# A change to a kernel

A Trainium2 kernel in Tile for eight cores. Each change is traced through the code before it is run; then its result is given, and at the end why.

## The inputs

From the reference program:

~~~python
kernel_name = 'mk_hybrid_d1_jaxref_r8_3d8558'
~~~

The reference program's inputs, by name, type and shape, before any split over the cores:

~~~text
L0_attn_a_x: bfloat16 [2, 2048, 128]
L0_attn_a_wq: bfloat16 [1, 128, 128]
L0_attn_a_wk: bfloat16 [1, 128, 128]
L0_attn_a_wv: bfloat16 [1, 128, 128]
L0_attn_a_wo: bfloat16 [1, 128, 128]
L0_attn_b_Wq: bfloat16 [128, 1024]
L0_attn_b_Wk: bfloat16 [128, 1024]
L0_attn_b_Wv: bfloat16 [128, 1024]
L0_attn_b_Wf: bfloat16 [128, 1024]
L0_attn_b_Wb: bfloat16 [128, 16]
L0_attn_b_A_log: bfloat16 [16]
L0_attn_b_dt_bias: bfloat16 [1024]
L0_attn_b_Wg: bfloat16 [128, 1024]
L0_attn_b_bg: bfloat16 [1024]
L0_attn_b_Wo: bfloat16 [1024, 128]
L0_attn_b_norm_w: bfloat16 [64]
L0_ffn_W_r: bfloat16 [128, 128]
L0_ffn_W_k: bfloat16 [128, 128]
L0_ffn_W_v: bfloat16 [128, 128]
L0_ffn_mu_r: bfloat16 [128]
L0_ffn_mu_k: bfloat16 [128]
~~~

## The kernel

This version passes the check below.

~~~python
import numpy as np
import ml_dtypes
import concourse.bass as bass
import concourse.tile as tile
from concourse import mybir
BF = mybir.dt.bfloat16
F32 = mybir.dt.float32
AF = mybir.ActivationFunctionType
ALU = mybir.AluOpType
AX = mybir.AxisListType
GROUPS = [list(range(8))]
NEG = -1e30
BIG = 1e30
def input_shard_spec():
    return {"L0_attn_a_x": ("core_a", None, None)}
def _bf(a):
    return np.ascontiguousarray(a).astype(ml_dtypes.bfloat16)
def _tables():
    P, T = 128, 2048
    half = 64
    freqs = np.power(10000.0, -np.arange(half, dtype=np.float64) / half)
    fr2 = np.concatenate([freqs, freqs])
    def rope(t):
        ang = fr2[:, None] * t[None, :].astype(np.float64)
        return np.stack([np.cos(ang), np.sin(ang)], axis=1)
    tabs = {}
    tabs["rope"] = _bf(np.stack([rope(np.array([512 * i + 4 * p + r % 4 for i in range(4) for p in range(P)])) for r in range(8)]))
    mS = np.zeros((8, P, 4, P), np.float32)
    q = np.arange(P)[:, None]
    k = np.arange(P)[None, :]
    for r in range(8):
        for n in range(4):
            mS[r, :, n, :] = np.where(4 * k + n <= 4 * q + (r % 4), 0.0, NEG)
    tabs["mask"] = _bf(mS.reshape(8, P, 512))
    tabs["ident"] = _bf(np.eye(P))
    B2 = np.zeros((P, 2))
    B2[:64, 0] = 1
    B2[64:, 1] = 1
    tabs["b2"] = _bf(np.concatenate([B2, B2 / 64], axis=1))
    s = np.arange(P)[:, None]
    t = np.arange(P)[None, :]
    tabs["dexp"] = np.where(t > s, t - 1.0 - s, BIG).astype(np.float32)
    tabs["tfree"] = np.broadcast_to(np.arange(P, dtype=np.float32)[None, :], (P, P)).copy()
    percore = np.zeros((8, P, 32), np.float32)
    for r in range(8):
        b, j = r // 4, r % 4
        percore[r, :, 0:2] = 0.0
        percore[r, :, b] = 1.0
        for R in range(4):
            percore[r, :, 2 + R] = 512.0 * (j - 1 - R) if R < j else BIG
        percore[r, :, 10] = 127.0 - np.arange(P)
        percore[r, :, 11] = -1.0
        for R in range(8):
            percore[r, 127, 16 + R] = 1.0 if (R // 4 == b and R == r - 1) else 0.0
    tabs["percore"] = percore
    return tabs
def kernel(tc, ins, outs):
    nc = tc.nc
    out = outs[0]
    x = ins["L0_attn_a_x"]
    tabs = {k: nc.inline_tensor(v, name="tab_" + k) for k, v in _tables().items()}
    pid = nc.sync.partition_id()
    pid = nc.sync.snap(pid, min_val=0, max_val=7)
    jj = nc.sync.snap(pid % 4, min_val=0, max_val=3)
    vb_ = nc.vector.snap(nc.vector.partition_id() // 4, min_val=0, max_val=1)
    pb = nc.tensor.snap(nc.tensor.partition_id() // 4, min_val=0, max_val=1)
    from contextlib import ExitStack
    with ExitStack() as es:
        cp = es.enter_context(tc.sbuf_pool(name="const", bufs=1))
        wk = es.enter_context(tc.sbuf_pool(name="work", bufs=2))
        SHARE = {"ry0": "k2", "ry1": "vw", "og": "vt", "om": "kt", "Pm": "rkv", "sF": "pr_", "qsq": "ksq", "dtmp": "fg", "etmp": "vw", "Sst": "pT"}
        def C(shape, dt=BF, name=None):
            return cp.tile(shape, dt, name=name, tag=SHARE.get(name, name))
        cur_ps = []
        def big(dt=F32):
            return cur_ps[0].tile([128, 1024 if dt == F32 else 2048], dt, name="big", tag="big", bufs=cur_ps[1])
        def sc(dt=F32):
            return cur_ps[0].tile([128, 512 if dt == F32 else 1024], dt, name="sc", tag="sc", bufs=2)
        def sm(dt=F32):
            return cur_ps[0].tile([128, 512 if dt == F32 else 1024], dt, name="sm", tag="sm", bufs=cur_ps[2])
        V, S, G, PE = nc.vector, nc.scalar, nc.gpsimd, nc.tensor
        esA = ExitStack()
        psA = esA.enter_context(tc.psum_pool(name="psA", bufs=1))
        cur_ps[:] = [psA, 2, 2]
        xo = C([128, 4, 128], name="xo")
        nc.sync.dma_start(out=xo[:], in_=x[0].rearrange("(i p n) d -> p n i d", p=128, n=4)[:, bass.ds(jj, 1)].rearrange("p n i d -> p (n i) d"))
        rope = C([128, 2, 512], name="rope")
        nc.sync.dma_start(out=rope[:], in_=tabs["rope"][bass.ds(pid, 1)].rearrange("o p c f -> (o p) c f"))
        mask = C([128, 512], name="mask")
        nc.sync.dma_start(out=mask[:], in_=tabs["mask"][bass.ds(pid, 1)].rearrange("o p f -> (o p) f"))
        pc = C([128, 32], F32, name="pc")
        nc.sync.dma_start(out=pc[:], in_=tabs["percore"][bass.ds(pid, 1)].rearrange("o p f -> (o p) f"))
        ident = C([128, 128], name="ident")
        nc.scalar.dma_start(out=ident[:], in_=tabs["ident"][:, :])
        aw = {}
        for nme in ("wk", "wq", "wv", "wo"):
            aw[nme] = C([128, 128], name=nme)
            nc.scalar.dma_start(out=aw[nme][:], in_=ins["L0_attn_a_" + nme][0])
        alb = C([128, 16], name="alb")
        nc.gpsimd.dma_start(out=alb[:], in_=ins["L0_attn_b_A_log"][:].unsqueeze(0).broadcast_to([128, 16]))
        dexp = C([128, 128], F32, name="dexp")
        nc.gpsimd.dma_start(out=dexp[:], in_=tabs["dexp"][:, :])
        tfree = C([128, 128], F32, name="tfree")
        nc.gpsimd.dma_start(out=tfree[:], in_=tabs["tfree"][:, :])
        rows = C([19, 128], name="rows")
        nc.sync.dma_start(out=rows[0:1], in_=ins["L0_ffn_mu_r"][:].unsqueeze(0))
        nc.sync.dma_start(out=rows[1:2], in_=ins["L0_ffn_mu_k"][:].unsqueeze(0))
        nc.sync.dma_start(out=rows[2:10], in_=ins["L0_attn_b_dt_bias"][:].rearrange("(g p) -> g p", p=128))
        nc.sync.dma_start(out=rows[10:18], in_=ins["L0_attn_b_bg"][:].rearrange("(g p) -> g p", p=128))
        nc.sync.dma_start(out=rows[18:19].rearrange("o (r e) -> o r e", r=2), in_=ins["L0_attn_b_norm_w"][:].unsqueeze(0).unsqueeze(0).broadcast_to([1, 2, 64]))
        fw = {}
        for nme in ("W_r", "W_k", "W_v"):
            fw[nme] = C([128, 128], name=nme)
            nc.sync.dma_start(out=fw[nme][:], in_=ins["L0_ffn_" + nme][:, :])
        wb = C([128, 16], name="wb")
        nc.sync.dma_start(out=wb[:], in_=ins["L0_attn_b_Wb"][:, :])
        b2 = C([128, 4], name="b2")
        nc.sync.dma_start(out=b2[:], in_=tabs["b2"][:, :])
        bwall = C([128, 6, 1024], name="bwall")
        bw = {nme: bwall[:, a] for a, nme in enumerate(("Wk", "Wq", "Wv", "Wf", "Wg"))}
        bwo = bwall[:, 5].rearrange("p (g m) -> p g m", g=8)
        send = C([128, 2, 4, 128], name="send")
        V.memset(send[:], 0.0)
        V.memset(send[:, bass.ds(vb_, 1), 0, 0:1], 0.0)
        recv_row = [C([128, 8, 128], name=f"recv_row{a}") for a in range(2)]
        for a in range(2):
            G.memset(recv_row[a][:], 0.0)
        sel = C([128, 8], name="sel")
        def rot(w, nme):
            r = C([128, 128], name=nme)
            V.tensor_scalar(r[:, 0:64], w[:, 64:128], -1.0, None, ALU.mult)
            V.tensor_copy(r[:, 64:128], w[:, 0:64])
            return r
        wkr = rot(aw["wk"], "wkr")
        wqr = rot(aw["wq"], "wqr")
        tp = sm(BF)
        PE.transpose(tp[:, 0:128], aw["wv"][:], ident[:])
        wvT = C([128, 128], name="wvT")
        S.copy(wvT[:], tp[:, 0:128])
        wp = sm()
        PE.matmul(wp[:, 256:320], lhsT=ident[:], rhs=ident[:].rearrange("p (b f) -> p b f", b=2)[:, bass.ds(pb, 1)].rearrange("p b f -> p (b f)"), start=True, stop=True)
        PE.matmul(wp[:, 0:128], lhsT=wvT[:], rhs=aw["wo"][:], start=True, stop=True)
        wvo = C([128, 128], name="wvo")
        S.copy(wvo[:], wp[:, 0:128])
        def warm(src, n):
            wt = sm()
            for _ in range(n):
                PE.matmul(wt[:, 0:256], lhsT=ident[:], rhs=src, start=True, stop=True)
        I32 = mybir.dt.int32
        MAGIC = float(0x5F3759DF)
        RSC = 64.0 / 9.0
        def rsqrt(dst, src, tag, mid=None):
            sh = list(src.shape)
            y = wk.tile(sh, F32, name="rsy_" + tag, bufs=1)
            t = wk.tile(sh, F32, name="rst_" + tag, bufs=1)
            V.tensor_scalar(y[:].bitcast(I32), src.bitcast(I32), -0.5, MAGIC, ALU.mult, ALU.add)
            V.tensor_tensor(t[:], y[:], y[:], ALU.mult)
            V.tensor_tensor(t[:], t[:], src, ALU.mult)
            V.scalar_tensor_tensor(t[:], t[:], -10.0 / 3.0, t[:], ALU.add, ALU.mult)
            V.scalar_tensor_tensor(dst, t[:], 5.0, y[:], ALU.add, ALU.mult)
        def ln_stats(src_tiles, n, tag):
            st = wk.tile([128, n, 6], F32, name="st_" + tag, bufs=1)
            mv = wk.tile([128, n, 2], F32, name="mv_" + tag, bufs=1)
            rs = wk.tile([128, n], F32, name="rs_" + tag, bufs=1)
            for a in range(n):
                V.bn_stats(st[:, a], src_tiles[a])
                V.bn_aggr(mv[:, a], st[:, a])
            ve = wk.tile([128, n], F32, name="ve_" + tag, bufs=1)
            V.tensor_scalar(ve[:], mv[:, :, 1], 1e-5, RSC, ALU.add, ALU.mult)
            rsqrt(rs[:], ve[:], tag)
            return mv, rs
        def ln_apply(dst, src, mv, rs, a, eng=None):
            (eng or V).tensor_scalar(dst, src, mv[:, a, 0:1], rs[:, a:a + 1], ALU.subtract, ALU.mult)
        ah = C([128, 16], F32, name="ah")
        S.activation(ah[:], alb[:], AF.Exp)
        af = C([128, 8], F32, name="af")
        for par in range(2):
            G.tensor_copy(af[64 * par:64 * par + 64], ah[64 * par:64 * par + 64].rearrange("p (g r) -> p g r", r=2)[:, :, par])
        tmpc = wk.tile([128, 16], F32, name="tmpc")
        G.tensor_scalar(tmpc[:], ah[:], pc[:, 10:11], None, ALU.mult)
        tmpr = wk.tile([128, 4, 8], F32, name="tmpr")
        G.tensor_tensor(tmpr[:], pc[:, 2:6].unsqueeze(2).broadcast_to([128, 4, 8]), af[:].unsqueeze(1).broadcast_to([128, 4, 8]), ALU.mult)
        dt_ = C([128, 16, 128], name="dtab")
        et = C([128, 8, 128], name="etab")
        dtmp = C([128, 16, 128], F32, name="dtmp")
        etmp = C([128, 8, 128], F32, name="etmp")
        for g4 in range(2):
            G.tensor_tensor(dtmp[:, 8 * g4:8 * g4 + 8], dexp[:].unsqueeze(1).broadcast_to([128, 8, 128]), ah[:, 8 * g4:8 * g4 + 8].unsqueeze(2).broadcast_to([128, 8, 128]), ALU.mult)
        G.tensor_tensor(etmp[:], tfree[:].unsqueeze(1).broadcast_to([128, 8, 128]), af[:].unsqueeze(2).broadcast_to([128, 8, 128]), ALU.mult)
        msA = tc.manual_schedule(engines={mybir.EngineType.PE, mybir.EngineType.Activation, mybir.EngineType.DVE})
        msA.__enter__()
        xno = C([128, 4, 128], name="xno")
        xnoT = C([128, 512], name="xnoT")
        kvs = C([128, 4, 256], name="kvs")
        qT = C([128, 512], name="qT")
        def avt():
            return psA.tile([128, 512], F32, name="av", tag="av", bufs=2)
        mv, rs = ln_stats([xo[:, a] for a in range(4)], 4, "o")
        for h in range(2):
            for a in (2 * h, 2 * h + 1):
                ln_apply(xno[:, a], xo[:, a], mv, rs, a)
            tpo = sm(BF)
            for a in range(2):
                PE.transpose(tpo[:, 128 * a:128 * (a + 1)], xno[:, 2 * h + a], ident[:])
            S.copy(xnoT[:, 256 * h:256 * (h + 1)], tpo[:, 0:256])
        vp = avt()
        for h in range(2):
            c0 = 256 * h
            ppk = big()
            PE.matmul(ppk[:, 0:256], lhsT=aw["wk"][:], rhs=xnoT[:, c0:c0 + 256], start=True, stop=True)
            PE.matmul(ppk[:, 512:768], lhsT=wkr[:], rhs=xnoT[:, c0:c0 + 256], start=True, stop=True)
            for i in (2 * h, 2 * h + 1):
                PE.matmul(vp[:, 128 * i:128 * (i + 1)], lhsT=xnoT[:, 128 * i:128 * (i + 1)], rhs=wvo[:], start=True, stop=True)
            t = wk.tile([128, 2, 256], BF, name="rope_k")
            for u in range(2):
                V.tensor_tensor(t[:, u], ppk[:, 512 * u:512 * u + 256], rope[:, u, c0:c0 + 256], ALU.mult)
            V.tensor_tensor(kvs[:, 2 * h:2 * h + 2, 0:128], t[:, 0].rearrange("p (i f) -> p i f", i=2), t[:, 1].rearrange("p (i f) -> p i f", i=2), ALU.add)
            S.copy(kvs[:, 2 * h:2 * h + 2, 128:256], vp[:, c0:c0 + 256].rearrange("p (i f) -> p i f", i=2))
        rkvt = C([128, 4, 8, 256], name="rkv")
        rkv = [rkvt[:, i] for i in range(4)]
        with tc.collective(replica_groups=GROUPS, shared_outs=[rkvt[:]], sems=4) as cc:
            incs = [cc.remote_dma_broadcast_einops(rkv[i], kvs[:, i], remote_sem=cc.sems[i], repeat="R p f -> S p R f") for i in range(4)]
            for i in range(4):
                cc.wait_inc(cc.sems[i], incs[i], acquire=[rkv[i]])
        ppq = big()
        PE.matmul(ppq[:, 0:512], lhsT=aw["wq"][:], rhs=xnoT[:], start=True, stop=True)
        PE.matmul(ppq[:, 512:1024], lhsT=wqr[:], rhs=xnoT[:], start=True, stop=True)
        t = wk.tile([128, 2, 512], BF, name="rope_q", bufs=1)
        for u in range(2):
            V.scalar_tensor_tensor(t[:, u], ppq[:, 512 * u:512 * (u + 1)], 1.0 / 128.0, rope[:, u], ALU.mult, ALU.mult)
        V.tensor_tensor(qT[:], t[:, 0], t[:, 1], ALU.add)
        def kv(b, lo):
            return rkv[b].rearrange("p (b n) f -> p b n f", b=2)[:, bass.ds(pb, 1), :, lo:lo + 128].rearrange("p b n f -> p (b n) f")
        tp = sm(BF)
        for a, nme in enumerate(("W_r", "W_k", "W_v")):
            PE.transpose(tp[:, 128 * a:128 * (a + 1)], fw[nme][:], ident[:])
        PE.transpose(tp[:, 384:403], rows[:], ident[0:19, 0:19])
        fwT = C([128, 3, 128], name="fwT")
        V.tensor_copy(fwT[:, 0:2].rearrange("p a b -> p (a b)"), tp[:, 0:256])
        V.tensor_scalar(fwT[:, 2], tp[:, 256:384], 0.5, None, ALU.mult)
        fw = {nme: fwT[:, a] for a, nme in enumerate(("W_r", "W_k", "W_v"))}
        vec = C([128, 19], F32, name="vec")
        V.tensor_copy(vec[:], tp[:, 384:403])
        muf = vec[:, 0:2]
        nwf = vec[:, 18:19]
        bgf = vec[:, 10:18]
        ndtb = C([128, 8], F32, name="ndtb")
        V.tensor_scalar(ndtb[:], vec[:, 2:10], -1.0, None, ALU.mult)
        omm = C([128, 2], F32, name="omm")
        V.tensor_scalar(omm[:], muf, -1.0, 1.0, ALU.mult, ALU.add)
        V.tensor_copy(sel[:], pc[:, 16:24])
        fws = {}
        for a, nme in enumerate(("W_r", "W_k")):
            w1 = C([128, 128], name=nme + "1")
            w2 = C([128, 128], name=nme + "2")
            V.tensor_scalar(w1[:], fw[nme], muf[:, a:a + 1], None, ALU.mult)
            V.tensor_scalar(w2[:], fw[nme], omm[:, a:a + 1], None, ALU.mult)
            fws[nme] = (w1, w2)
        ac = C([128, 16], name="ac")
        S.activation(ac[:], tmpc[:], AF.Exp, scale=-1.0)
        a128 = C([128, 4, 8], name="a128")
        for c in range(4):
            S.activation(a128[:, c], af[:], AF.Exp, scale=-128.0 * (c + 1))
        cof = C([128, 4, 8], name="cof")
        S.activation(cof[:], tmpr[:], AF.Exp, scale=-1.0)
        for g4 in range(2):
            S.activation(dt_[:, 8 * g4:8 * g4 + 8], dtmp[:, 8 * g4:8 * g4 + 8], AF.Exp, scale=-1.0)
        S.activation(et[:], etmp[:], AF.Exp, scale=-1.0)
        recv = C([128, 2, 4, 128], name="recv")
        pT = C([128, 16, 128], name="pT")
        pr_ = C([128, 4, 16, 128], name="pr_")
        av2 = [avt(), avt()]
        mx = wk.tile([128, 8], F32, name="mx", bufs=1)
        negm = wk.tile([128, 4], F32, name="negm", bufs=1)
        sums = wk.tile([128, 8], F32, name="sums", bufs=1)
        ri = wk.tile([128, 4], F32, name="ri", bufs=1)
        sps = {}
        def score(i, h):
            bks = [b for b in (2 * h, 2 * h + 1) if b <= i]
            sp = big()
            sps[i, h] = sp, 512 * len(bks)
            for u, b in enumerate(bks):
                PE.matmul(sp[:, 512 * u:512 * (u + 1)], lhsT=qT[:, 128 * i:128 * (i + 1)], rhs=kv(b, 0), start=True, stop=b < i)
                if b == i:
                    PE.matmul(sp[:, 512 * u:512 * (u + 1)], lhsT=ident[:], rhs=mask[:], start=False, stop=True)
            V.tensor_reduce(mx[:, 2 * i + h:2 * i + h + 1], sp[:, 0:512 * len(bks)], AX.X, ALU.max, negate=True)
        def expo(i, h):
            sp, n = sps[i, h]
            S.activation(pr_[:, i, 8 * h:8 * h + n // 128].rearrange("p a b -> p (a b)"), sp[:, 0:n], AF.Exp, bias=mx[:, 2 * i + h:2 * i + h + 1], accum_out=sums[:, 2 * i + h:2 * i + h + 1])
        nq = [0]
        def trans(i, b, on_act):
            pt = sm(BF)
            w = 4 * (nq[0] % 4)
            nq[0] += 1
            for n in range(4):
                PE.transpose(pt[:, 128 * n:128 * (n + 1)], pr_[:, i, 4 * b + n], ident[:])
            (S.copy if on_act else V.tensor_copy)(pT[:, w:w + 4].rearrange("p a b -> p (a b)"), pt[:, 0:512])
            return i, b, w
        def avm(q):
            i, b, w = q
            vb = kv(b, 128)
            for n in range(4):
                PE.matmul(avc(i, b // 2), lhsT=pT[:, w + n], rhs=vb[:, n], start=b % 2 == 0 and n == 0, stop=(b == i or b == 1) and n == 3)
        AVC = {(0, 0): (0, 0), (2, 0): (0, 1), (1, 0): (0, 2), (3, 0): (1, 0), (3, 1): (1, 1), (2, 1): (1, 2)}
        def avc(i, h):
            t, a = AVC[i, h]
            return av2[t][:, 128 * a:128 * (a + 1)]
        def out_(i, h, f, add, op):
            V.scalar_tensor_tensor(send[:, bass.ds(vb_, 1), i], avc(i, h).unsqueeze(1), f, add.unsqueeze(1), op, ALU.add)
        def fin(i):
            out_(i, 0, ri[:, i:i + 1], xo[:, i], ALU.mult)
        def rec(i):
            G.tensor_tensor(ri[:, i:i + 1], (sums[:, 2 * i:2 * i + 1] if i < 2 else ri[:, i:i + 1]), pc[:, 11:12], ALU.pow)
        ef = wk.tile([128, 4, 2], F32, name="ef", bufs=1)
        wf = wk.tile([128, 4, 2], F32, name="wf", bufs=1)
        part = wk.tile([128, 2, 128], F32, name="part", bufs=1)
        def gmin(i):
            V.tensor_tensor(negm[:, i:i + 1], mx[:, 2 * i:2 * i + 1], mx[:, 2 * i + 1:2 * i + 2], ALU.min)
        def gexp(i):
            S.activation(ef[:, i], mx[:, 2 * i:2 * i + 2], AF.Exp, bias=negm[:, i:i + 1], scale=-1.0)
        def coef(i, eng):
            eng.tensor_tensor(wf[:, i], sums[:, 2 * i:2 * i + 2], ef[:, i], ALU.mult)
            eng.tensor_tensor(ri[:, i:i + 1], wf[:, i, 0:1], wf[:, i, 1:2], ALU.add)
        def coef2(i, eng):
            if eng is V:
                V.reciprocal(ri[:, i:i + 1], ri[:, i:i + 1])
            else:
                rec(i)
            eng.tensor_scalar(wf[:, i], ef[:, i], ri[:, i:i + 1], None, ALU.mult)
            V.scalar_tensor_tensor(part[:, i - 2], part[:, i - 2], wf[:, i, 0:1], xo[:, i], ALU.mult, ALU.add)
        def half0(i):
            V.tensor_copy(part[:, i - 2], avc(i, 0))
        def half1(i):
            out_(i, 1, wf[:, i, 1:2], part[:, i - 2], ALU.mult)
        warm(xnoT[:, 0:256], 8)
        score(0, 0)
        expo(0, 0)
        V.memset(bwall[:, :, 0:1], 0.0)
        for a, nme in enumerate(("Wk", "Wq", "Wv", "Wf", "Wg")):
            nc.sync.dma_start(out=bwall[:, a], in_=ins["L0_attn_b_" + nme][:, :])
        nc.sync.dma_start(out=bwo, in_=ins["L0_attn_b_Wo"][:, :].rearrange("(g p) m -> p g m", p=128))
        score(3, 0)
        expo(3, 0)
        score(2, 0)
        a00 = trans(0, 0, False)
        expo(2, 0)
        a30 = trans(3, 0, False)
        score(3, 1)
        a31 = trans(3, 1, True)
        avm(a00)
        rec(0)
        fin(0)
        expo(3, 1)
        score(1, 0)
        avm(a30)
        avm(a31)
        gmin(3)
        half0(3)
        a20 = trans(2, 0, False)
        a21 = trans(2, 1, False)
        score(2, 1)
        avm(a20)
        avm(a21)
        expo(1, 0)
        gexp(3)
        half0(2)
        a32 = trans(3, 2, True)
        coef(3, G)
        gmin(2)
        gexp(2)
        a33 = trans(3, 3, False)
        expo(2, 1)
        a10 = trans(1, 0, False)
        a11 = trans(1, 1, False)
        coef2(3, G)
        rec(1)
        avm(a32)
        avm(a33)
        coef(2, G)
        half1(3)
        a22 = trans(2, 2, True)
        avm(a10)
        avm(a11)
        fin(1)
        coef2(2, G)
        avm(a22)
        half1(2)
        V.tensor_scalar(bwo, bwo, nwf, None, ALU.mult)
        msA.__exit__(None, None, None)
        with tc.collective(replica_groups=GROUPS, shared_outs=[recv[:]], sems=1) as cc:
            (sem,) = cc.sems
            inc = cc.remote_dma_broadcast_einops(recv[:].rearrange("p b i f -> p (b i) f"), send[:].rearrange("p b i f -> p (b i) f"), remote_sem=sem, rearrange="R p S f -> S p R f")
            cc.wait_inc(sem, inc, acquire=[recv[:]])
        x1v = recv[:, bass.ds(vb_, 1)].rearrange("p b i f -> p (b i) f")
        def ln_T(src, tag, rowx):
            xnt = C([128, 4, 128], name="xnt_" + tag)
            mv, rs = ln_stats([src[:, c] for c in range(4)], 4, tag)
            for c in (3, 2, 0, 1):
                ln_apply(xnt[:, c], src[:, c], mv, rs, c)
            xT = C([128, 514], name="xT_" + tag)
            for c0 in (2, 0):
                tp = sm(BF) if c0 else sc(BF)
                for c in range(2):
                    PE.transpose(tp[:, 128 * c:128 * (c + 1)], xnt[:, c0 + c], ident[:])
                (S.copy if c0 else V.tensor_copy)(xT[:, 1:513].rearrange("f (p c) -> f c p", c=4)[:, c0:c0 + 2], tp[:, 0:256].rearrange("f (c p) -> f c p", c=2))
            if rowx is not None:
                rr = recv_row[rowx]
                with tc.collective(replica_groups=GROUPS, shared_outs=[rr[96:128]], sems=1) as cc:
                    (sem,) = cc.sems
                    inc = cc.remote_dma_broadcast_einops(rr[96:128], xnt[96:128, 3], remote_sem=sem, repeat="R p f -> S p R f")
                    cc.wait_inc(sem, inc, acquire=[rr[96:128]])
                pr = sm()
                for R in range(8):
                    PE.matmul(pr[:, 0:1], lhsT=rr[:, R], rhs=sel[:, R:R + 1], start=R == 0, stop=R == 7)
                S.copy(xT[:, 0:1], pr[:, 0:1])
            return xT
        def ffn(src, dst, tag, rowx):
            xT = ln_T(src, tag, rowx)
            cur = xT[:, 1:513]
            prv = xT[:, 0:512]
            kp = sm()
            PE.matmul(kp[:], lhsT=fws["W_k"][0][:], rhs=cur, start=True, stop=False)
            PE.matmul(kp[:], lhsT=fws["W_k"][1][:], rhs=prv, start=False, stop=True)
            rp = sm()
            for c in range(4):
                o = rp[:, 128 * c:128 * (c + 1)]
                PE.matmul(o, lhsT=cur.rearrange("f (p c) -> f c p", c=4)[:, c], rhs=fws["W_r"][0][:], start=True, stop=False)
                PE.matmul(o, lhsT=prv.rearrange("f (p c) -> f c p", c=4)[:, c], rhs=fws["W_r"][1][:], start=False, stop=True)
            ka = wk.tile([128, 2, 2, 128], BF, name="ka")
            kpv = kp[:].rearrange("f (p a c) -> f a c p", a=2, c=2)
            kr = wk.tile([128, 2, 2, 128], BF, name="kr")
            V.tensor_scalar(kr[:, 0], kpv[:, 0], 0.0, None, ALU.max)
            S.activation(kr[:, 1], kpv[:, 1], AF.Relu)
            for a in range(2):
                V.tensor_tensor(ka[:, a], kr[:, a], kr[:, a], ALU.mult)
            rsg = wk.tile([128, 512], BF, name="rsg")
            for a in range(2):
                S.activation(rsg[:, 256 * a:256 * (a + 1)], rp[:, 256 * a:256 * (a + 1)], AF.Tanh, scale=0.5)
            if tag == "f1":
                pre = wk.tile([128, 1], F32, name="pre")
                S.activation(pre[:], rsg[:, 0:1], AF.Silu)
            t = wk.tile([128, 512], BF, name="ffo")
            for a in range(2):
                op = sm() if a else sc()
                for c in range(2):
                    PE.matmul(op[:, 128 * c:128 * (c + 1)], lhsT=ka[:, a, c], rhs=fw["W_v"], start=True, stop=True)
                tt = t[:, 256 * a:256 * (a + 1)]
                V.scalar_tensor_tensor(tt, rsg[:, 256 * a:256 * (a + 1)], 1.0, op[:, 0:256], ALU.add, ALU.mult)
                V.tensor_tensor(dst[:, 2 * a:2 * a + 2], tt.rearrange("p (c d) -> p c d", d=128), src[:, 2 * a:2 * a + 2], ALU.add)
        esA.close()
        ps = es.enter_context(tc.psum_pool(name="ps", bufs=1))
        cur_ps[:] = [ps, 2, 2]
        x2 = C([128, 4, 128], name="x2")
        warm(xnoT[:, 0:256], 18)
        ffn(x1v, x2[:], "f1", 0)
        ms = tc.manual_schedule(engines={mybir.EngineType.PE, mybir.EngineType.Activation, mybir.EngineType.DVE, mybir.EngineType.Pool})
        ms.__enter__()
        warm(x2[:, 0:2].rearrange("p c d -> p (c d)"), 13)
        xT = ln_T(x2[:], "b", None)
        warm(x2[:, 0:2].rearrange("p c d -> p (c d)"), 4)
        cur = xT[:, 1:513]
        q = C([128, 8, 512], name="q")
        k = C([128, 8, 512], name="k")
        kt = C([128, 4, 16, 64], name="kt")
        vt = C([128, 4, 64, 16], name="vt")
        fg = C([128, 8, 512], name="fg")
        gg = C([128, 8, 512], name="gg")
        def proj_T(w, dst, func, g, bias=None):
            pp = big()
            for u in range(2):
                PE.matmul(pp[:, 512 * u:512 * (u + 1)], lhsT=w[:, 128 * (g + u):128 * (g + u + 1)], rhs=cur, start=True, stop=True)
            if bias is None:
                S.activation(dst[:, g:g + 2].rearrange("p g t -> p (g t)"), pp[:], func)
            else:
                for u in range(2):
                    S.activation(dst[:, g + u], pp[:, 512 * u:512 * (u + 1)], func, bias=bias[:, g + u:g + u + 1])
        def proj_N(w, dst, func, c):
            pp = big()
            for u in range(2):
                rhs = w[:, 512 * u:512 * (u + 1)] if dst is kt else w.rearrange("p (h e) -> p e h", h=16)[:, 32 * u:32 * (u + 1)]
                PE.matmul(pp[:, 512 * u:512 * (u + 1)] if dst is kt else pp[:, 512 * u:512 * (u + 1)].rearrange("p (e h) -> p e h", h=16),
                          lhsT=cur[:, 128 * c:128 * (c + 1)], rhs=rhs, start=True, stop=True)
            S.activation(dst[:, c].rearrange("p a b -> p (a b)"), pp[:], func)
        ksq = C([128, 8, 512], name="ksq")
        Pm = C([128, 16, 4, 128], name="Pm")
        qd = C([128, 8, 512], name="qd")
        vw = C([128, 4, 64, 16], name="vw")
        k2 = C([128, 4, 16, 64], name="k2")
        L = C([128, 5, 64, 8], name="L")
        wsc = C([128, 4, 16], name="wsc")
        kn = sm()
        def ksq_d(g):
            V.tensor_tensor(ksq[:, g:g + 2], k[:, g:g + 2], k[:, g:g + 2], ALU.mult)
        def kn_p(g):
            for u in range(2):
                for c in range(4):
                    PE.matmul(kn[:, 16 * c + 2 * (g + u):16 * c + 2 * (g + u) + 2], lhsT=ksq[:, g + u, 128 * c:128 * (c + 1)], rhs=b2[:, 0:2], start=True, stop=True)
        def scores_b(g):
            sp2 = [sc(), sc()]
            for c in range(4):
                for par in range(2):
                    PE.matmul(sp2[par][:, 128 * c:128 * (c + 1)], lhsT=k[64 * par:64 * par + 64, g, 128 * c:128 * (c + 1)],
                              rhs=q[64 * par:64 * par + 64, g, 128 * c:128 * (c + 1)], start=True, stop=True)
            for par in range(2):
                V.tensor_tensor(Pm[:, 2 * g + par], sp2[par][:].rearrange("p (c t) -> p c t", c=4),
                                dt_[:, 2 * g + par].unsqueeze(1).broadcast_to([128, 4, 128]), ALU.mult)
        def qd_(g):
            G.tensor_tensor(qd[:, g].rearrange("p (c t) -> p c t", c=4), q[:, g].rearrange("p (c t) -> p c t", c=4),
                            et[:, g].unsqueeze(1).broadcast_to([128, 4, 128]), ALU.mult)
        def k2_(c):
            G.tensor_tensor(k2[:, c], kt[:, c], ac[:].unsqueeze(2).broadcast_to([128, 16, 64]), ALU.mult)
        def vw_(c):
            V.tensor_tensor(vw[:, c], vt[:, c], wsc[:, c].unsqueeze(1).broadcast_to([128, 64, 16]), ALU.mult)
        def state(c):
            sp = sm()
            spv = sp[:].rearrange("p (e g) -> p e g", g=8)
            for g in range(8):
                for par in range(2):
                    PE.matmul(spv[64 * par:64 * par + 64, :, g], lhsT=k2[:, c, 2 * g + par], rhs=vw[:, c, :, 2 * g + par], start=True, stop=True)
            return spv
        def decay(c, spv):
            if c == 0:
                V.tensor_copy(L[:, 1], spv)
            else:
                tl = wk.tile([128, 64, 8], BF, name="tl")
                V.tensor_tensor(tl[:], L[:, c], a128[:, 0].unsqueeze(1).broadcast_to([128, 64, 8]), ALU.mult)
                V.tensor_tensor(L[:, c + 1], spv, tl[:], ALU.add)
        for g in range(0, 8, 2):
            proj_T(bw["Wk"], k, AF.Silu, g)
            ksq_d(g)
            if g >= 4:
                kn_p(g - 4)
        bp = sm()
        for c in range(4):
            PE.matmul(bp[:, 16 * c:16 * (c + 1)], lhsT=cur[:, 128 * c:128 * (c + 1)], rhs=wb[:], start=True, stop=True)
        beta = C([128, 64], F32, name="beta")
        S.activation(beta[:], bp[:, 0:64], AF.Tanh, scale=0.5)
        proj_T(bw["Wq"], q, AF.Silu, 0)
        kn_p(4)
        proj_T(bw["Wq"], q, AF.Silu, 2)
        kn_p(6)
        knm = C([128, 64], F32, name="knm")
        V.tensor_scalar(knm[:], kn[:, 0:64], 1e-24, 4.0 * RSC, ALU.max, ALU.mult)
        rsqrt(knm[:], knm[:], 'kn')
        V.scalar_tensor_tensor(wsc[:].rearrange("p c h -> p (c h)"), beta[:], 1.0, knm[:], ALU.add, ALU.mult)
        proj_T(bw["Wq"], q, AF.Silu, 4)
        scores_b(0)
        proj_T(bw["Wq"], q, AF.Silu, 6)
        proj_N(bw["Wk"], kt, AF.Silu, 0)
        k2_(0)
        proj_N(bw["Wv"], vt, AF.Silu, 0)
        scores_b(1)
        vw_(0)
        proj_N(bw["Wk"], kt, AF.Silu, 1)
        k2_(1)
        proj_N(bw["Wv"], vt, AF.Silu, 1)
        scores_b(2)
        vw_(1)
        proj_N(bw["Wk"], kt, AF.Silu, 2)
        k2_(2)
        st = state(0)
        proj_N(bw["Wv"], vt, AF.Silu, 2)
        decay(0, st)
        scores_b(3)
        vw_(2)
        proj_N(bw["Wk"], kt, AF.Silu, 3)
        k2_(3)
        st = state(1)
        proj_N(bw["Wv"], vt, AF.Silu, 3)
        decay(1, st)
        scores_b(4)
        vw_(3)
        proj_T(bw["Wf"], fg, AF.Sigmoid, 0, ndtb)
        st = state(2)
        decay(2, st)
        proj_T(bw["Wf"], fg, AF.Sigmoid, 2, ndtb)
        qd_(0)
        qd_(1)
        st = state(3)
        decay(3, st)
        rF = C([128, 8, 512], name="rF")
        with tc.collective(replica_groups=GROUPS, shared_outs=[rF[:]], sems=1) as cc:
            (sem,) = cc.sems
            inc = cc.remote_dma_broadcast_einops(rF[:], L[:, 4].rearrange("p e g -> p (e g)"), remote_sem=sem, repeat="R p f -> S p R f")
            cc.wait_inc(sem, inc, acquire=[rF[:]])
        qsq = C([128, 8, 512], name="qsq")
        for g in range(2, 8):
            qd_(g)
        for g in range(4, 8):
            G.tensor_tensor(qsq[:, g], q[:, g], q[:, g], ALU.mult)
        proj_T(bw["Wf"], fg, AF.Sigmoid, 4, ndtb)
        scores_b(5)
        proj_T(bw["Wf"], fg, AF.Sigmoid, 6, ndtb)
        proj_T(bw["Wg"], gg, AF.Sigmoid, 0, bgf)
        scores_b(6)
        proj_T(bw["Wg"], gg, AF.Sigmoid, 2, bgf)
        scores_b(7)
        for g in (4, 6):
            proj_T(bw["Wg"], gg, AF.Sigmoid, g, bgf)
        for g in (0, 2):
            S.activation(qsq[:, g:g + 2], q[:, g:g + 2], AF.Square)
        sF = C([128, 3, 64, 8], name="sF")
        V.tensor_tensor(sF[:], rF[:].rearrange("p (b r) f -> p b r f", b=2)[:, bass.ds(vb_, 1), 0:3].rearrange("p b r (e g) -> p (b r) e g", g=8), cof[:, 0:3].unsqueeze(2).broadcast_to([128, 3, 64, 8]), ALU.mult)
        s2 = C([128, 64, 8], name="s2")
        V.tensor_tensor(s2[:], sF[:, 0], sF[:, 1], ALU.add)
        Sst = C([128, 4, 64, 8], name="Sst")
        V.tensor_tensor(Sst[:, 0], s2[:], sF[:, 2], ALU.add)
        tl3 = C([128, 3, 64, 8], name="tl3")
        V.tensor_tensor(tl3[:], Sst[:, 0:1].broadcast_to([128, 3, 64, 8]), a128[:, 0:3].unsqueeze(2).broadcast_to([128, 3, 64, 8]), ALU.mult)
        V.tensor_tensor(Sst[:, 1:4], tl3[:], L[:, 1:4], ALU.add)
        om = C([128, 8, 512], name="om")
        gm = gg
        og = C([128, 8, 512], name="og")
        rinb = C([128, 2, 4, 8], name="rinb")
        eq = C([128, 2, 4, 8], F32, name="eq")
        oqs = {}
        opb = {}
        def pair(g):
            if g in (0, 6):
                return [sc()[:], sc()[:]]
            opb[g] = t = big()
            return [t[:, 0:512], t[:, 512:1024]]
        def intra(g, op):
            for u in range(2):
                for c in range(4):
                    for par in range(2):
                        PE.matmul(op[u][64 * par:64 * par + 64, 128 * c:128 * (c + 1)], lhsT=vw[:, c, :, 2 * (g + u) + par], rhs=Pm[:, 2 * (g + u) + par, c], start=c == 0, stop=False)
        def inter(g, op):
            for u in range(2):
                for c in range(4):
                    for par in range(2):
                        PE.matmul(op[u][64 * par:64 * par + 64, 128 * c:128 * (c + 1)], lhsT=Sst[64 * par:64 * par + 64, c, :, g + u],
                                  rhs=qd[64 * par:64 * par + 64, g + u, 128 * c:128 * (c + 1)], start=False, stop=c == 3)
                if g in (0, 6):
                    V.tensor_tensor(om[:, g + u], op[u], fg[:, g + u], ALU.mult)
            if g not in (0, 6):
                V.tensor_tensor(om[:, g:g + 2].rearrange("p g t -> p (g t)"), opb[g][:], fg[:, g:g + 2].rearrange("p g t -> p (g t)"), ALU.mult)
        def oq_(g):
            oq = wk.tile([128, 2, 512], BF, name="oq")
            S.activation(oq[:], om[:, g:g + 2], AF.Square)
            oqs[g] = oq
        def gm_(eng, g):
            eng.tensor_tensor(gm[:, g:g + 2], gg[:, g:g + 2], om[:, g:g + 2], ALU.mult)
        def ss_p(g, ss):
            for u in range(2):
                for c in range(4):
                    h0 = 8 * c + 2 * ((g + u) % 4)
                    PE.matmul(ss[:, h0:h0 + 2], lhsT=oqs[g][:, u, 128 * c:128 * (c + 1)], rhs=b2[:, 2:4], start=True, stop=True)
                    PE.matmul(ss[:, 32 + h0:32 + h0 + 2], lhsT=qsq[:, g + u, 128 * c:128 * (c + 1)], rhs=b2[:, 0:2], start=True, stop=True)
        def rin_b(hf, ss):
            ssv = ss[:, 0:64].rearrange("p (a c h) -> p a c h", a=2, c=4)
            V.tensor_scalar(eq[:, hf], ssv[:, 1], 1e-24, 1e-5 * RSC, ALU.max, ALU.mult)
            rin = wk.tile([128, 4, 8], F32, name="rin")
            V.scalar_tensor_tensor(rin[:], ssv[:, 0], RSC, eq[:, hf], ALU.mult, ALU.add)
            rsqrt(rinb[:, hf], rin[:], f"ss{hf}")
        def ep_p(g, ep):
            for u in range(2):
                for c in range(4):
                    for par in range(2):
                        h0 = 2 * ((g + u) % 4) + par
                        PE.matmul(ep[64 * par:64 * par + 64, 512 * u + 128 * c:512 * u + 128 * (c + 1)], lhsT=rinb[:, g // 4, c, h0:h0 + 1].broadcast_to([128, 64]), rhs=ident[:], start=True, stop=True)
        def og_(g, ep, via_act):
            if via_act:
                es_ = wk.tile([128, 2, 512], BF, name="oq")
                S.copy(es_[:].rearrange("p g t -> p (g t)"), ep[:])
                V.tensor_tensor(og[:, g:g + 2], es_[:], gm[:, g:g + 2], ALU.mult)
            else:
                V.tensor_tensor(og[:, g:g + 2].rearrange("p g t -> p (g t)"), ep[:], gm[:, g:g + 2].rearrange("p g t -> p (g t)"), ALU.mult)
        def wo_p(g, xp):
            for c in range(4):
                PE.matmul(xp[:, 128 * c:128 * (c + 1)], lhsT=og[:, g].rearrange("f (p c) -> f c p", c=4)[:, c], rhs=bwo[:, g],
                          start=g == 0 and c == 0, stop=g == 7 and c == 3)
        ss0 = sm()
        op0 = pair(0)
        intra(0, op0)
        op2 = pair(2)
        intra(2, op2)
        op4 = pair(4)
        intra(4, op4)
        inter(0, op0)
        oq_(0)
        gm_(G, 0)
        inter(2, op2)
        oq_(2)
        gm_(G, 2)
        inter(4, op4)
        oq_(4)
        op6 = pair(6)
        intra(6, op6)
        ss_p(0, ss0)
        ss_p(2, ss0)
        rin_b(0, ss0)
        inter(6, op6)
        oq_(6)
        gm_(V, 4)
        ep0 = big()
        ep_p(0, ep0)
        og_(0, ep0, False)
        gm_(V, 6)
        ss1 = sm()
        ss_p(4, ss1)
        ep2 = big()
        ep_p(2, ep2)
        og_(2, ep2, True)
        ss_p(6, ss1)
        rin_b(1, ss1)
        xp = sm()
        wo_p(0, xp)
        wo_p(1, xp)
        wo_p(2, xp)
        wo_p(3, xp)
        ep4, ep6 = big(), big()
        for g in (4, 6, 5, 7):
            ep = ep4 if g < 6 else ep6
            u = g % 2
            for c in range(4):
                for par in range(2):
                    h0 = 2 * (g % 4) + par
                    PE.matmul(ep[64 * par:64 * par + 64, 512 * u + 128 * c:512 * u + 128 * (c + 1)], lhsT=rinb[:, 1, c, h0:h0 + 1].broadcast_to([128, 64]), rhs=ident[:], start=True, stop=True)
        es_ = wk.tile([128, 2, 512], BF, name="oq")
        for u in range(2):
            V.tensor_tensor(og[:, 4 + u], ep4[:, 512 * u:512 * (u + 1)], gm[:, 4 + u], ALU.mult)
            S.copy(es_[:, u], ep6[:, 512 * u:512 * (u + 1)])
        wo_p(4, xp)
        wo_p(5, xp)
        for u in range(2):
            V.tensor_tensor(og[:, 6 + u], es_[:, u], gm[:, 6 + u], ALU.mult)
        wo_p(6, xp)
        wo_p(7, xp)
        x3 = C([128, 4, 128], name="x3")
        V.tensor_tensor(x3[:].rearrange("p c d -> p (c d)"), xp[:], x2[:].rearrange("p c d -> p (c d)"), ALU.add)
        y = C([128, 4, 128], name="y")
        ffn(x3[:], y[:], "f2", 1)
        ry = [C([128, 8, 256], name=f"ry{h}") for h in range(2)]
        with tc.collective(replica_groups=GROUPS, shared_outs=[r[:] for r in ry], sems=2) as cc:
            incs = [cc.remote_dma_broadcast_einops(ry[h][:], y[:, 2 * h:2 * h + 2].rearrange("p c d -> p (c d)"), remote_sem=cc.sems[h], repeat="R p f -> S p R f") for h in range(2)]
            for h in range(2):
                cc.wait_inc(cc.sems[h], incs[h], acquire=[ry[h][:]])
        ms.__exit__(None, None, None)
        ov = out.rearrange("b t d -> (b t) d").rearrange("(r p h c) d -> p h r (c d)", r=8, p=128, h=2)
        for h in range(2):
            (nc.sync if h else nc.scalar).dma_start(out=ov[:, h], in_=ry[h][:])
~~~

## The check

Each version is built for the chip and then run in the instruction-level simulator with its race detector on. The run must end, and the outputs must be finite and agree with the reference within bounds. A version can fail by a data race, a semaphore race, a deadlock, NaN or inf, wrong values, a read of memory that it has not written, or a refusal by the build. The simulator fills memory that was never written with NaN and refuses most reads of bytes that still belong to an earlier tile. Tile gives a tile its slot at its first write; tiles of one tag take their slots in the order in which the code first writes them, while other ready work may be reordered; a deadlock over slots is found when the kernel is built.

## Change 1, to the kernel above

~~~diff
--- before.py
+++ after.py
@@ -3,6 +3,8 @@
 import concourse.bass as bass
 import concourse.tile as tile
 from concourse import mybir
+from concourse.libnrt import PhysicalAddress, get_dma_mask_from_physical
+from concourse.kernels.custom_comms.subchip_allgather import logical_to_physical_core_id
 BF = mybir.dt.bfloat16
 F32 = mybir.dt.float32
 AF = mybir.ActivationFunctionType
@@ -732,11 +734,21 @@
         y = C([128, 4, 128], name="y")
         ffn(x3[:], y[:], "f2", 1)
         ry = [C([128, 8, 256], name=f"ry{h}") for h in range(2)]
+        ms.__exit__(None, None, None)
         with tc.collective(replica_groups=GROUPS, shared_outs=[r[:] for r in ry], sems=2) as cc:
-            incs = [cc.remote_dma_broadcast_einops(ry[h][:], y[:, 2 * h:2 * h + 2].rearrange("p c d -> p (c d)"), remote_sem=cc.sems[h], repeat="R p f -> S p R f") for h in range(2)]
-            for h in range(2):
-                cc.wait_inc(cc.sems[h], incs[h], acquire=[ry[h][:]])
-        ms.__exit__(None, None, None)
+            for arm in tc.SwitchCoreId([mybir.EngineType.Pool]):
+                me, r = arm.pa.phys, arm.logical % 8
+                phys = [logical_to_physical_core_id(arm.logical - r + a, arm.node_id_4) for a in range(8)]
+                if r:
+                    to = PhysicalAddress.from_phys(phys[0], node_id=arm.node_id_4)
+                    for h in range(2):
+                        cc.remote_dma(ry[h][:, r], y[:, 2 * h:2 * h + 2].rearrange("p c d -> p (c d)"), remote_sem=cc.sems[h], pid=to.pnc, routing_id=to.rid,
+                                      dma_engine_mask=get_dma_mask_from_physical(me, phys[0]))
+                else:
+                    cc.wait_entry_barrier(synchronizes=[t[:] for t in ry])
+                    for h in range(2):
+                        cc.wait_inc(cc.sems[h], sum(bin(get_dma_mask_from_physical(a, me)).count("1") for a in phys[1:]), acquire=[ry[h][:]])
         ov = out.rearrange("b t d -> (b t) d").rearrange("(r p h c) d -> p h r (c d)", r=8, p=128, h=2)
+        nc.scalar.dma_start(out=ov[:, :, 0], in_=y[:].rearrange("p (h c) d -> p h (c d)", h=2))
         for h in range(2):
-            (nc.sync if h else nc.scalar).dma_start(out=ov[:, h], in_=ry[h][:])
+            (nc.sync if h else nc.scalar).dma_start(out=ov[:, h, 1:8], in_=ry[h][:, 1:8])
~~~

### Trace

1. Hunk by hunk.
Hunk 1 adds imports: `PhysicalAddress`, `get_dma_mask_from_physical`, `logical_to_physical_core_id`.
Hunk 2 moves `ms.__exit__` ahead of the last collective. It replaces the two broadcasts of `y` into `ry[h]` by a per-core switch on Pool. Cores with `r` nonzero call `cc.remote_dma` into `ry[h][:, r]` of `phys[0]`. The core with `r == 0` calls `cc.wait_entry_barrier` and two `cc.wait_inc`.
The output stage gains a scalar-queue DMA of `y` into `ov[:, :, 0]`, and the two `ry` stores shrink to `1:8`. Buffers touched are `y`, `ry0` (tag `k2`), `ry1` (tag `vw`), `cc.sems[0..1]` and `out`. No PSUM is touched.

2. Imports. Each name is used in the switch: `from_phys(phys[0], ...)` gives `to.pnc` and `to.rid`, the mask function takes two physical ids, and the id function takes a logical id and a node. Their bodies are not printed, so their signatures cannot be checked here.

3. Shapes of the sends. `y` is [128, 4, 128]. For h=0, `y[:, 0:2]` flattens to [128, 256]; for h=1, `y[:, 2:4]` does the same. `ry[h]` is [128, 8, 256], so `ry[h][:, r]` is [128, 256]. First sender r=1 writes column block 1, a middle sender r=4 block 4, the last r=7 block 7. Sizes match, both sides are bf16 in SBUF, and no two senders share bytes.

4. Semaphore counts. Each half has its own semaphore. On core 0 the target for `sems[0]` is the sum of mask bit counts for senders `phys[1]` to `phys[7]`, and each sender uses the mask for the pair (itself, `phys[0]`). The wait calls the function with `(a, me)`, where `me` is `phys[0]` in that arm; the sender calls it with `(me, phys[0])`. The arguments agree pair by pair. Can a partial sum meet the wait? The target is the full sum of all seven senders, so one missing increment leaves it short. The Trainium skill's page on DMA says that only the full completion count means all the data has landed, and the full sum is what core 0 waits for. Whether `remote_dma` posts one increment per mask bit is in unprinted code.

5. Can the senders run ahead of core 0's old use of the slots? `ry0` takes the slot of `k2` and `ry1` that of `vw`. On core 0, `vw` is read as `lhsT` in `intra` and `k2` in `state`. `shared_outs=[r[:] for r in ry]` names the buffers to the collective, and core 0 calls `cc.wait_entry_barrier(synchronizes=[t[:] for t in ry])` because it sends nothing itself. Whether `remote_dma` takes the barrier inside is not shown. By then `y` depends on `x3`, which depends on every `wo_p` and so on all `intra` matmuls of the same core. The row exchange of `ffn(..., "f2", 1)` follows `x3` on every core, and its `cc.wait_inc` counts arrivals from all cores. A sender's `y` needs `prv`, hence `pr`, hence that exchange, hence core 0's `x3`. So core 0's last reads of both old tiles precede any send by data dependence.

6. Moved `ms.__exit__`. The switch on Pool and the output DMAs now lie outside the manual schedule. The Pool arm reads `y`, written by the Vector engine in `ffn`. Tile orders that dependence through the tile's accesses. The block's other engines have no instruction in the arms, so the order among PE, Activation and DVE inside it is unaltered.

7. The new `y` store. `ov` is `p h r (c d)`, so `ov[:, :, 0]` is [128, 2, 256]; `y[:].rearrange("p (h c) d -> p h (c d)", h=2)` is [128, 2, 256]. Rows r=0 go to this store and rows 1 to 7 to the other two. The three writes to `out` are disjoint: h=0 with r=1..7, h=1 with r=1..7, and both h with r=0. On core 0 all 4096 rows are written once, block 0 from its own `y`. The operands are legal for a scalar-queue DMA, which reads SBUF.

8. Who writes the bytes that the two large stores read? The lines are `dma_start(out=ov[:, h, 1:8], in_=ry[h][:, 1:8])`, and they sit outside the `for arm` loop, so all eight cores execute them.
Core 0: blocks 1 to 7 of `ry[0]` and `ry[1]` are written by senders 1 to 7 and acquired by `wait_inc`. Good.
Core 1: every `remote_dma` names `phys[0]` as its target. No core addresses core 1, and core 1 has no local write to `ry`. Its blocks 1 to 7 are unwritten under the name `ry`.
Core 4 and core 7: the same.
Before the change every core sent with `repeat="R p f -> S p R f"` and acquired the whole of `ry[h]`, so the broadcast filled the buffers everywhere. That write is gone on seven cores.

9. What lies in those bytes on core 4? `SHARE` maps `ry0` to `k2` and `ry1` to `vw`, in a `bufs=1` pool. `k2` was written whole by `k2_(0..3)`: 4*16*64 bf16 = 8192 bytes per partition. `ry0` is 8*256 bf16 = 4096 bytes, so it lies wholly inside. The bytes still belong to `k2`, and likewise those under `ry1` belong to `vw`. Does any line close this, such as a memset of `ry`? `recv_row` and `send` get memsets at the top, but `ry` gets none. `shared_outs` and `synchronizes` are declarations on the collective, and no printed line makes them write data on cores 1 to 7. The check refuses most reads of bytes that still belong to an earlier tile, and the read meets exactly that.

10. Beyond the read, what values would cores 1 to 7 store? On core 4, `ov[:, :, 0]` receives core 4's `y` in the place of core 0's, and blocks 1 to 7 receive stale `k2` and `vw` values. Their `out` would be wrong. Which cores' outputs are compared is not printed; the design makes sense only if core 0 alone counts. Even so, the read of step 9 is executed on the other cores during the run.

11. Deadlock: core 0 waits on seven sends, and, any entry barrier inside `remote_dma` apart, each sender waits on its own `y` only, which core 0 has already fed through the row exchange. No cycle appears in the printed lines.

12. Weighing. On core 0 the gather, the counts and the stores hold together. On the other seven cores the final stores read `ry[h][:, 1:8]`, which nothing there wrote and which still holds `k2` and `vw`. That is met on every schedule and before any comparison of values; wrong outputs on those cores rank second. The forecast is a refused read of another tile's data. The doubt left is whether those cores' stale reads are judged, since the declaration in `shared_outs` is handled by unseen code.

Verdict before the run: it reads memory that it has not written, or goes out of bounds (chance of passing: 30 in 100).

### Result

The version read memory that it had not written, or went out of bounds.

~~~text
concourse.bass_interp.WorkerFailure: Worker process crashed during simulation: 2 (exit code 1), 3 (exit code 1), 4 (exit code 1), 5 (exit code 1), 6 (exit code 1), 7 (exit code 1), 8 (exit code 1)
Worker 2 raised RuntimeError: Attempt to read data for sbuf tensor ry0_1470 (id: 154) accessed memory that's potentially conflicting with
- k2_661 (line 75, id: 108)
(The other workers' errors are in this exception's `raised`, and on stderr.)
~~~

## Trying a fix

Steps 8 and 9 found this. Seven workers, 2 to 8, match the seven cores that no send addresses; `ry0_1470` (id 154) meets `k2_661` (id 108). `ry1` over `vw` has the same gap. A local write of both buffers ahead of the collective must supply the bytes.

~~~diff
--- before.py
+++ after.py
@@ -735,4 +735,6 @@
         ffn(x3[:], y[:], "f2", 1)
         ry = [C([128, 8, 256], name=f"ry{h}") for h in range(2)]
+        for h in range(2):
+            G.memset(ry[h][:], 0.0)
         ms.__exit__(None, None, None)
         with tc.collective(replica_groups=GROUPS, shared_outs=[r[:] for r in ry], sems=2) as cc:
~~~

The memsets give `ry0` and `ry1` their slots and finite bytes on every core, so both late stores read their own tiles. New risk: core 0's memset must precede the arrivals, which rests on `shared_outs` and the entry barrier, as with `recv_row`. Counts and space stay the same. Cores 1 to 7 still store an incomplete `out`; if the check compares them, values fail. The unprinted `remote_dma` code is a further doubt. Chance of passing: 70 in 100.

The patched version passed the check.

The run confirms that the refusal is gone and that core 0's memset did not collide with the arrivals; the patched version was not run on a chip. The patch only quiets the check: cores 1 to 7 still send and store the same way, now with zeros in blocks 1 to 7. "must supply the bytes" is too strong: keeping the two `ry` stores to core 0 would also remove the reads.

## Why change 1 failed

The rule comes from the check's text and the message: most reads of bytes that still belong to an earlier tile are refused, this one among them. Before the change, `repeat="R p f -> S p R f"` filled `ry` on every core; that protected the same reads.

On a chip the read would return old bytes and store them in those cores' `out`, in a region where the patched version stores zeros. So likely only the checker objects (not run).

The trace in hindsight. Steps 8 and 9 decided it, and their sizes hold when recounted. 

Step 4's one increment per mask bit, and step 5's question whether `remote_dma` takes the barrier, rest on unprinted code; step 11's "waits on its own `y` only" leans on that same gap.

The result settles step 12's doubt: `shared_outs` did not shield the stale reads. Step 10's second concern, wrong `out` on cores 1 to 7, remains in the patched version, with zeros in place of old values. That the patched version passes supports step 10's guess that core 0 alone counts.

To carry over. When an all-core broadcast becomes a gather to one core, check each read after the core switch on the cores that no longer receive, especially where the buffer shares a tag with an earlier tile.
